# A change to a kernel

A Trainium2 kernel in raw Bass. Each change is traced through the code before it is run; then its result is given, and at the end why.

## The inputs

From the reference program:

~~~python
kernel_name = 'mk_macaron_d2_jaxref_r8_ac9f55'
~~~

The reference program's inputs, by name, type and shape:

~~~text
L0_attn_x: float32 [8, 256, 128]
L0_attn_W_f: float32 [384, 128]
L0_attn_b_f: float32 [384]
L0_attn_W_down: float32 [128, 192]
L0_ffn_W_router: float32 [8, 128]
L0_ffn_W_gate: float32 [8, 512, 128]
L0_ffn_W_up: float32 [8, 512, 128]
L0_ffn_W_down: float32 [8, 128, 512]
L1_attn_Wq: float32 [128, 128]
L1_attn_bq: float32 [128]
L1_attn_Wk: float32 [128, 128]
L1_attn_bk: float32 [128]
L1_attn_Wv: float32 [128, 128]
L1_attn_bv: float32 [128]
L1_attn_Wo: float32 [128, 128]
L1_attn_bo: float32 [128]
L1_ffn_Wg: float32 [16, 128]
L1_ffn_W1: float32 [16, 128, 128]
L1_ffn_b1: float32 [16, 128]
L1_ffn_W2: float32 [16, 128, 128]
L1_ffn_b2: float32 [16, 128]
L1_ffn_W3: float32 [16, 128, 128]
L1_ffn_b3: float32 [16, 128]
~~~

## The kernel

This version passes the check below. Parts that the changes do not touch are left out, as marked.

~~~python
from contextlib import ExitStack
import numpy as np
import concourse.bass as bass
import concourse.mybir as mybir
P = 128
TOK = 2048
SEQ = 256
CH = 4
CT = TOK // CH
TI = CT // P
NB = CT // SEQ
D = 128
E0, F0, FB = 8, 512, 4
E1 = 16
GR = 4
H, HD = 16, 8
HG = 4
EH = 192
MROW = 28
SCALE = 1.0 / float(np.sqrt(np.float32(HD)))
EPS = 1e-5
S0N, S1N = E0 * FB, E1
LAG = 4
C_ID, C_IOTA, C_TRI, C_MLQ, C_MLK, C_POW, C_EPS = 0, 128, 144, 160, 161, 162, 166
C_MASK1, C_MASK2, C_END = 170, 298, 426
JOBS = [("F1", c) for c in range(CH)] + [("F2", c) for c in range(CH)] \
     + [("G1", c) for c in range(CH)] + [("G2", c) for c in range(CH)]
def job_of(stage, c):
    return JOBS.index((stage, c))
def first_step(j):
    return S0N * min(j, 8) + S1N * max(j - 8, 0)
def steps(j):
    return S0N if j < 8 else S1N
def norm_pieces(stage, c):
    return [(n, stage, c) for n in ("ln_stats", "ln_rstd", "ln_scale", "ln_transpose", "ln_hi", "ln_lo")]
def weigh_pieces(stage, c):
    names = ["route_logits"]
    names += ["f_top", "f_gap", "f_places", "f_gates"] if stage[0] == "F" else \
        ["g_exp", "g_sigmoid", "g_groups", "g_choose", "g_top", "g_places", "g_weights"]
    return [(n, stage, c) for n in names + ["route_transpose", "route_out"]]
def route_pieces(stage, c):
    return norm_pieces(stage, c) + weigh_pieces(stage, c)
def attention_pieces(c):
    units = NB * HG
    out = []
    for i in range(2 * HG):
        out += [("att_qk", c, i)] + ([("att_qk_hi", c, i - 1), ("att_qk_split", c, i - 1)] if i else [])
    out += [("att_v", c, 0), ("att_qk_hi", c, 2 * HG - 1), ("att_qk_split", c, 2 * HG - 1), ("att_v_out", c, 0)]
    out += [("att_keys", c, 0)]
    for p in range(3):
        out += [("att_max", c, 0, p), ("att_max_out", c, 0, p)]
    out += [("att_keys", c, 1), ("att_shift", c, 0), ("att_shift_out", c, 0)]
    tail = []
    for u in range(units):
        more = u + 1 < units
        body = [("att_exp", c, u, 0)]
        for p in range(3):
            body += [("att_max", c, u + 1, p)] * more + [("att_exp_out", c, u, p)]
            body += [("att_exp", c, u, p + 1)] * (p < 2) + [("att_max_out", c, u + 1, p)] * more
        body += [("att_keys", c, u + 2)] * (u + 2 < units)
        body += [("att_shift", c, u + 1), ("att_shift_out", c, u + 1)] * more
        if tail:
            mixed = []
            for k, piece in enumerate(body):
                mixed.append(piece)
                mixed += tail[k * len(tail) // len(body):(k + 1) * len(tail) // len(body)]
            body, tail = mixed, []
        out += body + [("att_pv", c, u), ("att_pv_out", c, u)]
        if (u + 1) % HG == 0:
            b = u // HG
            if b + 1 < NB:
                out += [("att_v", c, b + 1), ("att_v_out", c, b + 1)]
            for t in range(SEQ // P):
                tail += [(n, c, b, t) for n in ("att_gather", "att_norm", "att_turn", "att_turn_out", "att_out", "att_add")]
    return out + tail
def side_pieces(j):
    out = []
    if j < 3:
        out += route_pieces("F1", j + 1)
    if j == 0:
        return out
    stage, c = JOBS[j - 1]
    out += [("post_transpose", j - 1, 0), ("post_add", j - 1, 0)]
    if stage == "F1":
        out += norm_pieces("A", c)
        for k in range(2):
            out += [(n, c, k) for n in ("rec_project", "rec_gates", "rec_input", "rec_scan")]
        out += [("rec_down", c, 0), ("rec_add", c, 0)]
        out += route_pieces("F2", c)
    elif stage == "F2":
        out += route_pieces("G1", c)
    elif stage == "G1":
        out += norm_pieces("B", c) + attention_pieces(c) + route_pieces("G2", c)
    return out
NORMS = [("F1", 0)] + [(p[1], p[2]) for j in range(len(JOBS)) for p in side_pieces(j) if p[0] == "ln_stats"]
ROUTES = [x for x in NORMS if x[0] in ("F1", "F2", "G1", "G2")]
def build(nc, x_d, const_d, wf_d, wg_d, ws_d, wa_d, wfd_d, wo_d, bf_d, b13_d, b2_d, aug_d, bv_d, bo_d, out_d):
    f32, f32r, bf16, u32 = mybir.dt.float32, mybir.dt.float32r, mybir.dt.bfloat16, mybir.dt.uint32
    ALU, ACT, AX = mybir.AluOpType, mybir.ActivationFunctionType, mybir.AxisListType
    ctx = ExitStack()
    with ctx:
        def sb(name, shape, dt=f32):
            return ctx.enter_context(nc.sbuf_tensor(name, shape, dt))
        def ps(name):
            return ctx.enter_context(nc.psum_tensor(name, [P, 512], f32))
        def sem(name):
            return ctx.enter_context(nc.semaphore(name))
        x = sb("x", [P, CH * TI, D])
        w_hi = sb("w_hi", [P, E0, 3 * F0], f32r)
        w_lo = sb("w_lo", [P, E0, 3 * F0], f32r)
        ws_hi = sb("ws_hi", [P, 536], f32r)
        ws_lo = sb("ws_lo", [P, 536], f32r)
        arena = sb("arena", [P, 2, 1536])
# ... lines 114 to 136 left out
        bf_half = sb("bf_half", [P, 4])
# ... lines 138 to 164 left out
        den = sb("den", [P, TI])
        rec = arena[:, :, :].rearrange("p a n -> p (a n)")
        r_a, r_z, r_g = (rec[:, i * CT:(i + 1) * CT] for i in range(3))
        r_h = [rec[:, (3 + k) * CT:(4 + k) * CT] for k in range(2)]
        prob = rec[:, 0:3 * CT]
        o_pad = rec[:, 3 * CT:5 * CT].rearrange("p (g t) -> p g t", g=HG)
        wh = w_hi[:, 4:8, :].rearrange("p a n -> p (a n)")
        wl = w_lo[:, 4:8, :].rearrange("p a n -> p (a n)")
# ... lines 173 to 179 left out
        w_scr = nc.dram_tensor("w_scr", (len(JOBS), E1, CT), f32, kind="Internal").ap()
        pg = [ps(f"pg{i}") for i in range(2)]
        pu = [ps(f"pu{i}") for i in range(2)]
        pacc = ps("pacc")
        pa, pb, pc = ps("pa"), ps("pb"), ps("pc")
        consts_in, smalls_in, x_in = sem("consts_in"), sem("smalls_in"), [sem(f"x_in{i}") for i in range(CH)]
        staged = [sem(f"staged{i}") for i in range(2)]
        w_split = sem("w_split")
        ws_split = sem("ws_split")
        setup_dve = sem("setup_dve")
        dve_chain, pool_chain = sem("dve_chain"), sem("pool_chain")
        gate_mm, up_mm, down_mm = sem("gate_mm"), sem("up_mm"), sem("down_mm")
        silu_done, weighted, hid_done, hi_done, lo_done = (
            sem(n) for n in ("silu_done", "weighted", "hid_done", "hi_done", "lo_done"))
        wbc_in = [sem(f"wbc_in{i}") for i in range(4)]
        wTm_in, b2_mm = sem("wTm_in"), sem("b2_mm")
        y_out, y_turned, x_added = sem("y_out"), sem("y_turned"), sem("x_added")
        ln_mv, ln_rs, ln_nrm, ln_T, ln_hi, ln_lo = (
            sem(n) for n in ("ln_mv", "ln_rs", "ln_nrm", "ln_T", "ln_hi", "ln_lo"))
        lg_mm, lg_read, lg_act, act_exp, w_tm, wT_mm, wT_out, w_stored = (
            sem(n) for n in ("lg_mm", "lg_read", "lg_act", "act_exp", "w_tm", "wT_mm", "wT_out", "w_stored"))
        rec_mm, rec_sig, rec_h, rec_y, rec_x = (sem(n) for n in ("rec_mm", "rec_sig", "rec_h", "rec_y", "rec_x"))
        qk_mm, qk_rd, qk_res = sem("qk_mm"), sem("qk_rd"), sem("qk_res")
        v_mm, v_out = sem("v_mm"), sem("v_out")
        k_zero, k_apart = sem("k_zero"), sem("k_apart")
        s1_mm, s1_max, m_T, q_shift, s2_mm, s2_exp, pv_mm, pv_out = (
            sem(n) for n in ("s1_mm", "s1_max", "m_T", "q_shift", "s2_mm", "s2_exp", "pv_mm", "pv_out"))
        o_T, o_nrm, o_T2, o_T2out, att_y, att_x = (
            sem(n) for n in ("o_T", "o_nrm", "o_T2", "o_T2out", "att_y", "att_x"))
        stored = sem("stored")
        block = ctx.enter_context(nc.Block())
        smalls = [(wfd[:, :, :], wfd_d), (wo[:, :], wo_d), (bf[:, :], bf_d), (b13[:, :, :], b13_d), (b2[:, :], b2_d),
                  (bv[:, :], bv_d.to_broadcast([P, D])), (bo[:, :], bo_d)]
        def nth_norm(stage, c):
            return NORMS.index((stage, c)) + 1
        def nth_route(stage, c):
            return ROUTES.index((stage, c)) + 1
        def norm_target(stage, c):
            if stage in ("A", "B"):
                return a_hi[:, :], a_lo[:, :]
            return n_hi[:, c * CT:(c + 1) * CT], n_lo[:, c * CT:(c + 1) * CT]
        def x_ready(eng, stage, c):
            if stage == "F1":
                eng.wait_ge(x_in[c], 16)
            elif stage == "F2":
                eng.wait_ge(rec_x, c + 1)
            elif stage == "G2":
                eng.wait_ge(att_x, 4 * (c + 1))
            else:
                eng.wait_ge(x_added, {"A": 0, "G1": 4, "B": 8}[stage] + c + 1)
        def place(j):
            pieces = side_pieces(j)
            skip = 3 * (LAG + 1) if j else 0
            at = {}
            for k, piece in enumerate(pieces):
                at.setdefault(skip + k * (3 * steps(j) - skip) // len(pieces), []).append(piece)
            return at
        placed = [place(j) for j in range(len(JOBS))]
        def pieces_at(j, i, subs):
            return [piece for s in subs for piece in placed[j].get(3 * i + s, [])]
        @block.tensor
        def _(pe):
            def mm3(out, lh, ll, rh, rl, start=True, stop=True):
                nc.tensor.matmul(out, lh, rh, start=start, stop=False)
                nc.tensor.matmul(out, lh, rl, start=False, stop=False)
                return nc.tensor.matmul(out, ll, rh, start=False, stop=stop)
            reader = {"pa": None, "pb": None, "pc": None}
            def take(bank):
                if reader[bank] is not None:
                    pe.wait_ge(*reader[bank])
            def ln_transpose(stage, c):
                n = nth_norm(stage, c)
                pe.wait_ge(ln_nrm, n)
                take("pa")
                for t in range(TI):
                    last = nc.tensor.transpose(pa[:, t * P:(t + 1) * P], nrm[:, t, :], ident)
                last.then_inc(ln_T, 1)
                reader["pa"] = (ln_lo, n)
            def route_logits(stage, c):
                n = nth_norm(stage, c)
                e, off = (E0, 512) if stage[0] == "F" else (E1, 520)
                pe.wait_ge(ln_hi, n)
                pe.wait_ge(ln_lo, n)
                take("pb")
                for t in range(TI):
                    s = slice(c * CT + t * P, c * CT + (t + 1) * P)
                    last = mm3(pb[:, t * e:(t + 1) * e], n_hi[:, s], n_lo[:, s], ws_hi[:, off:off + e], ws_lo[:, off:off + e])
                last.then_inc(lg_mm, 1)
                reader["pb"] = (lg_read, nth_route(stage, c))
            def route_transpose(stage, c):
                n = nth_route(stage, c)
                e = E0 if stage[0] == "F" else E1
                pe.wait_ge(w_tm, n)
                take("pb")
                for t in range(TI):
                    last = nc.tensor.transpose(pb[0:e, t * P:(t + 1) * P], wtm[:, t, 0:e], ident)
                last.then_inc(wT_mm, 1)
                reader["pb"] = (wT_out, n)
            def post_transpose(j, _):
                pe.wait_ge(y_out, j + 1)
                take("pc")
                for t in range(TI):
                    last = nc.tensor.transpose(pc[:, t * P:(t + 1) * P], y_fm[:, t * P:(t + 1) * P], ident)
                last.then_inc(y_turned, 1)
                reader["pc"] = (x_added, j + 1)
            def rec_project(c, k):
                pe.wait_ge(ln_hi, nth_norm("A", c))
                pe.wait_ge(ln_lo, nth_norm("A", c))
                for i, (name, bank) in enumerate((("pa", pa), ("pb", pb))):
                    take(name)
                    o = (2 * k + i) * P
                    last = mm3(bank[:, :], ws_hi[:, o:o + P], ws_lo[:, o:o + P], a_hi[:, :], a_lo[:, :])
                    reader[name] = (rec_sig, 3 * (2 * c + k) + 2) if i == 0 else (rec_h, 2 * c + k + 1)
                last.then_inc(rec_mm, 1)
            def rec_down(c, _):
                pe.wait_ge(rec_h, 2 * (c + 1))
                take("pc")
                for t in range(TI):
                    s = slice(t * P, (t + 1) * P)
                    nc.tensor.matmul(pc[:, s], r_h[0][:, s], wfd[:, 0, :], start=True, stop=False)
                    last = nc.tensor.matmul(pc[:, s], r_h[1][0:EH - P, s], wfd[0:EH - P, 1, :], start=False, stop=True)
                last.then_inc(rec_y, 1)
                reader["pc"] = (rec_x, c + 1)
            def att_qk(c, i):
                if i == 0:
                    pe.wait_ge(ln_hi, nth_norm("B", c))
                    pe.wait_ge(ln_lo, nth_norm("B", c))
                    pe.wait_ge(w_split, E0 + 6)
                g, what = i // 2, i % 2
                name, bank = (("pa", pa), ("pb", pb))[what]
                take(name)
                o = (what * HG + g) * P
                mm3(bank[:, :], wa_hi[:, o:o + P], wa_lo[:, o:o + P], a_hi[:, :], a_lo[:, :], stop=False)
                nc.tensor.matmul(bank[:, :], aug_hi[:, o:o + P], pos_r, start=False, stop=False)
                nc.tensor.matmul(bank[:, :], aug_lo[:, o:o + P], pos_r, start=False, stop=True).then_inc(qk_mm, 1)
                reader[name] = (qk_res, 8 * c + i + 1)
            def att_v(c, b):
                take("pc")
                for t in range(SEQ // P):
                    s = slice(b * SEQ + t * P, b * SEQ + (t + 1) * P)
                    last = mm3(pc[:, t * P:(t + 1) * P], a_hi[:, s], a_lo[:, s], wa_hi[:, 1024:1152], wa_lo[:, 1024:1152])
                last.then_inc(v_mm, 1)
                reader["pc"] = (v_out, 2 * c + b + 1)
            def att_max(c, u, p):
                b, g = divmod(u, HG)
                nth = 3 * (8 * c + u) + p
                name, bank = "pa", pa
                if p == 0:
                    pe.wait_ge(k_apart, 2 * (8 * c + u + 1))
                take(name)
                heads = range(4) if p == 0 else range(2 * p - 2, 2 * p)
                w = P if p == 0 else SEQ
                for i, h in enumerate(heads):
                    t0 = b * SEQ + (0 if p == 0 else P)
                    nc.tensor.matmul(bank[:, i * w:(i + 1) * w], q_r[:, g, t0:t0 + P],
                                     k_one[:, u % 2, h, 0:w], start=True, stop=False)
                    last = nc.tensor.matmul(bank[:, (i + 1) * w - P:(i + 1) * w], ident_b[:, :], mask1_b[:, :],
                                            start=False, stop=True)
                last.then_inc(s1_mm, 1)
                reader[name] = (s1_max, nth + 1)
            def att_shift(c, u):
                pe.wait_ge(s1_max, 3 * (8 * c + u + 1))
                take("pb")
                for t in range(SEQ // P):
                    last = nc.tensor.transpose(pb[:, t * P:(t + 1) * P], mpad[:, t, :], ident)
                last.then_inc(m_T, 1)
                reader["pb"] = (q_shift, 8 * c + u + 1)
            def att_exp(c, u, p):
                b, g = divmod(u, HG)
                nth = 3 * (8 * c + u) + p
                name, bank = "pb", pb
                if p == 0:
                    pe.wait_ge(q_shift, 8 * c + u + 1)
                take(name)
                heads = range(4) if p == 2 else range(2 * p, 2 * p + 2)
                w = P if p == 2 else SEQ
                for i, h in enumerate(heads):
                    s0 = P if p == 2 else 0
                    nc.tensor.matmul(bank[:, i * w:(i + 1) * w], k_one[:, u % 2, h, s0:s0 + P],
                                     qs_r[:, u % 2, SEQ - w:SEQ], start=True, stop=False)
                    last = nc.tensor.matmul(bank[:, i * w:i * w + P], ident_b[:, :], mask2_b[:, :],
                                            start=False, stop=True)
                last.then_inc(s2_mm, 1)
                reader[name] = (s2_exp, nth + 1)
            def att_pv(c, u):
                b, g = divmod(u, HG)
                pe.wait_ge(s2_exp, 3 * (8 * c + u + 1))
                if g == 0:
                    pe.wait_ge(v_out, 2 * c + b + 1)
                take("pc")
                for h in range(4):
# ... lines 371 to 376 left out
                reader["pc"] = (pv_out, 8 * c + u + 1)
            def att_gather(c, b, t):
                k = 2 * (2 * c + b) + t
                pe.wait_ge(pv_out, 4 * (2 * c + b + 1))
                take("pc")
                for g in range(HG):
                    last = nc.tensor.transpose(pc[:, g * P:(g + 1) * P], o_pad[:, g, t * P:(t + 1) * P], ident)
                last.then_inc(o_T, 1)
                reader["pc"] = (o_nrm, k + 1)
            def att_turn(c, b, t):
                k = 2 * (2 * c + b) + t
                take("pc")
                nc.tensor.transpose(pc[:, 0:P], o_tm[:, :, :].rearrange("p h d -> p (h d)"), ident).then_inc(o_T2, 1)
                reader["pc"] = (o_T2out, k + 1)
            def att_out(c, b, t):
                k = 2 * (2 * c + b) + t
                take("pc")
                nc.tensor.matmul(pc[:, 0:P], o_fm[:, :], wo[:, :], start=True, stop=False)
                nc.tensor.matmul(pc[:, 0:P], ones_row[:, :], bo[:, :], start=False, stop=True).then_inc(att_y, 1)
                reader["pc"] = (att_x, k + 1)
# ... lines 397 to 400 left out
            def run(j, i, sub):
                for name, *args in pieces_at(j, i, [sub]):
                    if name in mine:
                        mine[name](*args)
            def weights(j, i):
                if j < 8:
                    e, f = divmod(i, FB)
                    part = lambda w, k: w[:, e, k * F0 + f * P:k * F0 + (f + 1) * P]
                    return [(part(w_hi, k), part(w_lo, k)) for k in range(3)], e + 1
                q, r = divmod(i, 4)
                part = lambda w, k: w[:, q, r * 3 * P + k * P:r * 3 * P + (k + 1) * P]
                return [(part(w_hi, k), part(w_lo, k)) for k in range(3)], E0 + q + 1
            def down(n):
                j = n // S0N if n < 8 * S0N else 8 + (n - 8 * S0N) // S1N
                i = n - first_step(j)
                if i == 0 and j:
                    pe.wait_ge(y_out, j)
                first = i == 0
                if first and j >= 8:
                    pe.wait_ge(wTm_in, 16 * (j - 7))
                    nc.tensor.matmul(pacc[:, :], b2[:, :], wTm[:, :], start=True, stop=False).then_inc(b2_mm, 1)
                    first = False
                w, _ = weights(j, i)
                pe.wait_ge(lo_done, n + 1)
                mm3(pacc[:, :], w[2][0], w[2][1], h_hi[:, n % 4, :], h_lo[:, n % 4, :], start=first,
                    stop=i == steps(j) - 1).then_inc(down_mm, 1)
            pe.wait_ge(consts_in, 16)
            pe.wait_ge(ws_split, 1)
            pe.wait_ge(setup_dve, 1)
            for name, *args in route_pieces("F1", 0):
                if name in mine:
                    mine[name](*args)
            for j in range(len(JOBS)):
                c = JOBS[j][1]
                s = slice(c * CT, (c + 1) * CT)
                pe.wait_ge(ln_lo, nth_norm(*JOBS[j]))
                for i in range(steps(j)):
                    n = first_step(j) + i
                    w, split = weights(j, i)
                    pe.wait_ge(w_split, split)
                    if n >= 2:
                        pe.wait_ge(silu_done, n - 1)
                    mm3(pg[n % 2][:, :], *w[0], n_hi[:, s], n_lo[:, s]).then_inc(gate_mm, 1)
                    run(j, i, 0)
                    if n >= 2:
                        pe.wait_ge(hid_done, n - 1)
                    mm3(pu[n % 2][:, :], *w[1], n_hi[:, s], n_lo[:, s]).then_inc(up_mm, 1)
                    run(j, i, 1)
# ... lines 449 to 456 left out
        def _(act):
            def ln_hi_part(stage, c):
                n = nth_norm(stage, c)
                act.wait_ge(ln_T, n)
                nc.scalar.activation(norm_target(stage, c)[0], pa[:, :], ACT.Copy).then_inc(ln_hi, 1)
            def f_gap(stage, c):
                act.wait_ge(lg_act, nth_route(stage, c))
                nc.scalar.activation(egap[:, :], gap[:, :], ACT.Exp).then_inc(act_exp, 1)
            def g_exp(stage, c):
                act.wait_ge(lg_mm, nth_route(stage, c))
                nc.scalar.activation(lg[:, :, :], pb[:, 0:TI * E1].rearrange("p (t e) -> p t e", t=TI), ACT.Exp,
                                     scale=-1.0).then_inc(lg_read, 1)
            def route_out(stage, c):
                n = nth_route(stage, c)
                e = E0 if stage[0] == "F" else E1
                act.wait_ge(wT_mm, n)
                if n > 1:
                    act.wait_ge(w_stored, 16 * (n - 1))
                nc.scalar.activation(wT[0:e, :], pb[0:e, :], ACT.Copy).then_inc(wT_out, 1)
                act.wait_ge(wT_out, n)
                act.dma_start(w_scr[job_of(stage, c), 0:e, :], wT[0:e, :]).then_inc(w_stored, 16)
            def rec_gates(c, k):
                m = 2 * c + k
                act.wait_ge(rec_mm, m + 1)
                if m:
                    act.wait_ge(rec_h, m)
                else:
                    act.wait_ge(w_split, E0)
                nc.scalar.activation(r_a, pa[:, :], ACT.Sigmoid, bias=bf_neg[:, 2 * k:2 * k + 1],
                                     scale=-1.0).then_inc(rec_sig, 1)
                nc.scalar.activation(r_z, pa[:, :], ACT.Sigmoid, bias=bf[:, 2 * k:2 * k + 1]).then_inc(rec_sig, 1)
                nc.scalar.activation(r_g, pb[:, :], ACT.Sigmoid, bias=bf[:, 2 * k + 1:2 * k + 2]).then_inc(rec_sig, 1)
            def att_qk_hi(c, i):
                g, what = i // 2, i % 2
                act.wait_ge(qk_mm, 8 * c + i + 1)
                nth = 8 * c + i
                if nth >= 2:
                    act.wait_ge(qk_res, nth - 1)
                nc.scalar.activation(qk_hi[:, i % 2, :], (pa, pb)[what][:, :], ACT.Copy).then_inc(qk_rd, 1)
            def att_keys(c, u):
                b, g = divmod(u, HG)
                act.wait_ge(qk_res, 8 * c + 2 * g + 2)
                act.wait_ge(k_zero, 1)
                if 8 * c + u >= 2:
                    act.wait_ge(s2_mm, 3 * (8 * c + u - 1))
                for h in (0, 1):
                    r = slice(32 * h, 32 * h + 32)
                    last = nc.scalar.activation(k_one[r, u % 2, h, :], k_r[r, g, b * SEQ:(b + 1) * SEQ].bitcast(f32), ACT.Copy)
                last.then_inc(k_apart, 1)
            def att_exp_out(c, u, p):
                nth = 3 * (8 * c + u) + p
                bank = pb
                act.wait_ge(s2_mm, nth + 1)
                if p == 0 and 8 * c + u:
                    act.wait_ge(pv_mm, 8 * c + u)
                nc.scalar.activation(prob[:, p * CT:(p + 1) * CT], bank[:, :], ACT.Exp, scale=SCALE).then_inc(s2_exp, 1)
            def att_pv_out(c, u):
                g = u % HG
                act.wait_ge(pv_mm, 8 * c + u + 1)
                if g == 0 and 8 * c + u:
                    act.wait_ge(o_T, 2 * ((8 * c + u) // HG))
                nc.scalar.activation(o_pad[:, g, :], pc[:, 0:SEQ], ACT.Copy).then_inc(pv_out, 1)
            def att_turn_out(c, b, t):
                k = 2 * (2 * c + b) + t
                act.wait_ge(o_T2, k + 1)
                if k:
                    act.wait_ge(att_y, k)
                nc.scalar.activation(o_fm[:, :], pc[:, 0:P], ACT.Copy).then_inc(o_T2out, 1)
            mine = dict(ln_hi=ln_hi_part, f_gap=f_gap, g_exp=g_exp, route_out=route_out, rec_gates=rec_gates,
                        att_qk_hi=att_qk_hi, att_keys=att_keys, att_exp_out=att_exp_out, att_pv_out=att_pv_out,
                        att_turn_out=att_turn_out)
            def round_hidden(n):
                act.wait_ge(weighted, n + 1)
                if n >= 4:
                    act.wait_ge(down_mm, n - 3)
                nc.scalar.activation(h_hi[:, n % 4, :], hid[:, n % 4, :], ACT.Copy).then_inc(hi_done, 1)
            def take_sum(j):
                act.wait_ge(down_mm, first_step(j + 1))
                if j:
                    act.wait_ge(y_turned, j)
                nc.scalar.activation(y_fm[:, :], pacc[:, :], ACT.Copy).then_inc(y_out, 1)
            act.wait_ge(smalls_in, 16 * len(smalls))
            for name, *args in route_pieces("F1", 0):
                if name in mine:
                    mine[name](*args)
            for j in range(len(JOBS)):
                for i in range(steps(j)):
                    n = first_step(j) + i
# ... lines 545 to 560 left out
        def _(pool):
            chain = [0]
            def link(ins):
                chain[0] += 1
                ins.then_inc(pool_chain, 1)
                pool.wait_ge(pool_chain, chain[0])
            def ln_rstd(stage, c):
                n = nth_norm(stage, c)
                pool.wait_ge(ln_mv, n)
                link(nc.gpsimd.tensor_tensor(rstd[:, :], mv[:, :, 1], const[:, C_EPS:C_EPS + TI], ALU.add))
                nc.gpsimd.tensor_tensor(rstd[:, :], rstd[:, :], const[:, C_POW:C_POW + TI], ALU.pow).then_inc(ln_rs, 1)
            mine = dict(ln_rstd=ln_rstd)
            def run(j, i, subs):
                for name, *args in pieces_at(j, i, subs):
                    if name in mine:
                        mine[name](*args)
            pool.wait_ge(consts_in, 16)
            for name, *args in route_pieces("F1", 0):
                if name in mine:
                    mine[name](*args)
            for j in range(len(JOBS)):
                for i in range(steps(j)):
                    n = first_step(j) + i
                    run(j, i, (0,))
                    pool.wait_ge(hid_done, n + 1)
                    if j < 8:
                        load = n // FB
                    else:
                        load = 8 * E0 + (n - 8 * S0N)
                    pool.wait_ge(wbc_in[load % 4], 16 * (load // 4 + 1))
                    nc.gpsimd.tensor_tensor(hid[:, n % 4, :], hid[:, n % 4, :], wbc[:, load % 4, :],
                                            ALU.mult).then_inc(weighted, 1)
                    run(j, i, (1, 2))
        @block.vector
        def _(dve):
            chain = [0]
            def link(ins):
                chain[0] += 1
                ins.then_inc(dve_chain, 1)
                dve.wait_ge(dve_chain, chain[0])
            tt, ts = nc.vector.tensor_tensor, nc.vector.tensor_scalar
            def ln_stats(stage, c):
                n = nth_norm(stage, c)
                x_ready(dve, stage, c)
                if n > 1:
                    dve.wait_ge(ln_rs, n - 1)
                for t in range(TI):
                    last = nc.vector.bn_stats(stats[:, t, :], x[:, c * TI + t, :])
                link(last)
                for t in range(TI):
                    last = nc.vector.bn_aggr(mv[:, t, :], stats[:, t, :])
                last.then_inc(ln_mv, 1)
            def ln_scale(stage, c):
                n = nth_norm(stage, c)
                dve.wait_ge(ln_rs, n)
                dve.wait_ge(ln_mv, n)
                if n > 1:
                    dve.wait_ge(ln_T, n - 1)
                for t in range(TI):
                    last = ts(nrm[:, t, :], x[:, c * TI + t, :], mv[:, t, 0:1], rstd[:, t:t + 1], ALU.subtract, ALU.mult)
                last.then_inc(ln_nrm, 1)
            def ln_lo_part(stage, c):
                n = nth_norm(stage, c)
                dve.wait_ge(ln_hi, n)
                hi, lo = norm_target(stage, c)
                tt(lo, pa[:, :], hi.bitcast(f32), ALU.subtract).then_inc(ln_lo, 1)
            def top_of(values, e):
                for t in range(TI):
                    last = nc.vector.max(top[:, t, :], values[:, t, 0:e])
                link(last)
                for t in range(TI):
                    last = nc.vector.max_index(topi[:, t, :], top[:, t, :], values[:, t, 0:e])
                link(last)
                link(nc.vector.tensor_copy(topf[:, :, :], topi[:, :, :]))
            def places(e, k):
                iota = const[:, C_IOTA:C_IOTA + e].unsqueeze(1).unsqueeze(3).to_broadcast([P, TI, e, k])
                want = topf[:, :, 0:k].unsqueeze(2).to_broadcast([P, TI, e, k])
                link(tt(hot[:, :, 0:e, 0:k], iota, want, ALU.is_equal))
            def f_top(stage, c):
                n = nth_route(stage, c)
                dve.wait_ge(lg_mm, n)
                nc.vector.tensor_copy(lg[:, :, 0:E0], pb[:, 0:TI * E0].rearrange("p (t e) -> p t e", t=TI)).then_inc(lg_read, 1)
                dve.wait_ge(lg_read, n)
                top_of(lg, E0)
                tt(gap[:, :], top[:, :, 1], top[:, :, 0], ALU.subtract).then_inc(lg_act, 1)
            def f_places(stage, c):
                places(E0, 2)
            def f_gates(stage, c):
                n = nth_route(stage, c)
                dve.wait_ge(act_exp, n)
                link(ts(den[:, :], egap[:, :], 1.0, None, ALU.add))
                link(nc.vector.reciprocal(gk[:, :, 0], den[:, :]))
                link(tt(gk[:, :, 1], gk[:, :, 0], egap[:, :], ALU.mult))
                link(tt(hot[:, :, 0:E0, 0:2], hot[:, :, 0:E0, 0:2],
                        gk[:, :, :].unsqueeze(2).to_broadcast([P, TI, E0, 2]), ALU.mult))
                if n > 1:
                    dve.wait_ge(wT_mm, n - 1)
                nc.vector.tensor_reduce(wtm[:, :, 0:E0], hot[:, :, 0:E0, 0:2], AX.X, ALU.add).then_inc(w_tm, 1)
            def g_sigmoid(stage, c):
                n = nth_route(stage, c)
                dve.wait_ge(lg_read, n)
                link(ts(lg[:, :, :], lg[:, :, :], 1.0, None, ALU.add))
                link(nc.vector.reciprocal(sc[:, :, :], lg[:, :, :]))
            s4 = sc[:, :, :].rearrange("p t (g e) -> p t g e", g=GR)
            m4 = lg[:, :, :].rearrange("p t (g e) -> p t g e", g=GR)
            def g_groups(stage, c):
                link(nc.vector.tensor_reduce(gmax[:, :, :], s4, AX.X, ALU.max))
                other = gmax[:, :, :].unsqueeze(2).to_broadcast([P, TI, GR, GR])
                own = gmax[:, :, :].unsqueeze(3).to_broadcast([P, TI, GR, GR])
                before = const[:, C_TRI:C_TRI + GR * GR].rearrange("p (a b) -> p a b", a=GR).unsqueeze(1) \
                    .to_broadcast([P, TI, GR, GR])
                link(tt(gcmp[:, :, :, :], other, own, ALU.is_gt))
                link(tt(gcmq[:, :, :, :], other, own, ALU.is_equal))
                link(tt(gcmq[:, :, :, :], gcmq[:, :, :, :], before, ALU.mult))
                link(tt(gcmp[:, :, :, :], gcmp[:, :, :, :], gcmq[:, :, :, :], ALU.add))
            def g_choose(stage, c):
                link(nc.vector.tensor_reduce(gsel[:, :, :], gcmp[:, :, :, :], AX.X, ALU.add))
                link(ts(gsel[:, :, :], gsel[:, :, :], 1.5, None, ALU.is_lt))
                link(ts(gsel1[:, :, :], gsel[:, :, :], 1.0, None, ALU.subtract))
                link(tt(m4, s4, gsel[:, :, :].unsqueeze(3).to_broadcast([P, TI, GR, 4]), ALU.mult))
                link(tt(m4, m4, gsel1[:, :, :].unsqueeze(3).to_broadcast([P, TI, GR, 4]), ALU.add))
            def g_top(stage, c):
                top_of(lg, E1)
            def g_places(stage, c):
                places(E1, 4)
            def g_weights(stage, c):
                n = nth_route(stage, c)
                link(nc.vector.tensor_reduce(lg[:, :, :], hot[:, :, :, :], AX.X, ALU.add))
                link(tt(sc[:, :, :], sc[:, :, :], lg[:, :, :], ALU.mult))
                link(nc.vector.tensor_reduce(den[:, :], sc[:, :, :], AX.X, ALU.add))
                link(nc.vector.reciprocal(gap[:, :], den[:, :]))
                link(ts(gap[:, :], gap[:, :], 2.5, None, ALU.mult))
                dve.wait_ge(wT_mm, n - 1)
                tt(wtm[:, :, :], sc[:, :, :], gap[:, :].unsqueeze(2).to_broadcast([P, TI, E1]), ALU.mult).then_inc(w_tm, 1)
            def post_add(j, _):
                c = JOBS[j][1]
                dve.wait_ge(y_turned, j + 1)
                xs = x[:, c * TI:(c + 1) * TI, :].rearrange("p t d -> p (t d)")
                nc.vector.scalar_tensor_tensor(xs, pc[:, :], 0.5, xs, ALU.mult, ALU.add).then_inc(x_added, 1)
            def rec_input(c, k):
                m = 2 * c + k
                dve.wait_ge(rec_sig, 3 * (m + 1))
                link(nc.vector.scalar_tensor_tensor(r_g, pb[:, :], bf_half[:, 2 * k + 1:2 * k + 2], r_g, ALU.add, ALU.max))
                link(tt(r_g, r_g, r_z, ALU.mult))
            def rec_scan(c, k):
                if c:
                    dve.wait_ge(rec_y, c)
                for b in range(NB):
                    s = slice(b * SEQ, (b + 1) * SEQ)
                    last = nc.vector.tensor_tensor_scan(r_h[k][:, s], r_a[:, s], r_g[:, s], 0.5, ALU.mult, ALU.add)
                last.then_inc(rec_h, 1)
            def rec_add(c, _):
                dve.wait_ge(rec_y, c + 1)
                xs = x[:, c * TI:(c + 1) * TI, :].rearrange("p t d -> p (t d)")
                tt(xs, pc[:, :], xs, ALU.add).then_inc(rec_x, 1)
            def att_qk_split(c, i):
                g, what = i // 2, i % 2
                dve.wait_ge(qk_rd, 8 * c + i + 1)
                if c:
                    dve.wait_ge(pv_mm, 8 * c)
                ml = const[:, (C_MLQ, C_MLK)[what]:(C_MLQ, C_MLK)[what] + 1]
                nc.vector.scalar_tensor_tensor((q_r, k_r)[what][:, g, :], qk_hi[:, i % 2, :].bitcast(f32), ml,
                                               (pa, pb)[what][:, :], ALU.mult, ALU.add).then_inc(qk_res, 1)
            def att_v_out(c, b):
                dve.wait_ge(v_mm, 2 * c + b + 1)
                if 2 * c + b:
                    dve.wait_ge(pv_mm, 4 * (2 * c + b))
                for t in range(SEQ // P):
                    last = tt(vpad[:, t, :, 0:HD], pc[:, t * P:(t + 1) * P].rearrange("p (h d) -> p h d", h=H),
                              bv[:, :].rearrange("p (h d) -> p h d", h=H), ALU.add)
                last.then_inc(v_out, 1)
            def att_keys(c, u):
                b, g = divmod(u, HG)
                dve.wait_ge(qk_res, 8 * c + 2 * g + 2)
                dve.wait_ge(k_zero, 1)
                if 8 * c + u >= 2:
                    dve.wait_ge(s2_mm, 3 * (8 * c + u - 1))
                for h in (2, 3):
                    r = slice(32 * h, 32 * h + 32)
                    last = nc.vector.tensor_copy(k_one[r, u % 2, h, :], k_r[r, g, b * SEQ:(b + 1) * SEQ])
                last.then_inc(k_apart, 1)
            def att_max_out(c, u, p):
                nth = 3 * (8 * c + u) + p
                bank = pa
                dve.wait_ge(s1_mm, nth + 1)
                if p == 0 and 8 * c + u:
                    dve.wait_ge(m_T, 8 * c + u)
                k, w = (4, P) if p == 0 else (2, SEQ)
                h0 = 0 if p < 2 else 2
                out = mpad[:, min(p, 1), :].rearrange("p (h r) -> p h r", r=32)[:, h0:h0 + k, MROW]
                nc.vector.tensor_reduce(out, bank[:, :].rearrange("p (h w) -> p h w", w=w), AX.X, ALU.max,
                                        negate=True).then_inc(s1_max, 1)
            def att_shift_out(c, u):
                b, g = divmod(u, HG)
                dve.wait_ge(m_T, 8 * c + u + 1)
                if 8 * c + u >= 2:
                    dve.wait_ge(s2_mm, 3 * (8 * c + u - 1))
                tt(qs_r[:, u % 2, :], pb[:, 0:SEQ], q_r[:, g, b * SEQ:(b + 1) * SEQ].bitcast(f32), ALU.add).then_inc(q_shift, 1)
            def att_norm(c, b, t):
                k = 2 * (2 * c + b) + t
                dve.wait_ge(o_T, k + 1)
                heads = pc[:, :].rearrange("p (h r) -> p h r", r=32)
                link(nc.vector.reciprocal(rden[:, :], heads[:, :, HD]))
                if k:
                    dve.wait_ge(o_T2, k)
                tt(o_tm[:, :, :], heads[:, :, 0:HD], rden[:, :].unsqueeze(2).to_broadcast([P, H, HD]), ALU.mult).then_inc(o_nrm, 1)
            def att_add(c, b, t):
                k = 2 * (2 * c + b) + t
                dve.wait_ge(att_y, k + 1)
                xs = x[:, c * TI + 2 * b + t, :]
                tt(xs, pc[:, 0:P], xs, ALU.add).then_inc(att_x, 1)
            mine = dict(ln_stats=ln_stats, ln_scale=ln_scale, ln_lo=ln_lo_part, f_top=f_top, f_places=f_places,
                        f_gates=f_gates, g_sigmoid=g_sigmoid, g_groups=g_groups, g_choose=g_choose, g_top=g_top,
                        g_places=g_places, g_weights=g_weights, post_add=post_add, rec_input=rec_input,
                        rec_scan=rec_scan, rec_add=rec_add, att_qk_split=att_qk_split, att_v_out=att_v_out,
                        att_keys=att_keys, att_max_out=att_max_out, att_shift_out=att_shift_out,
                        att_norm=att_norm, att_add=att_add)
            def run(j, i, subs):
                for name, *args in pieces_at(j, i, subs):
                    if name in mine:
                        mine[name](*args)
            def split_block(k, hi, lo, width):
                dve.wait_ge(staged[k % 2], 16 * (k // 2 + 1))
                src = arena[:, k % 2, 0:width]
                link(nc.vector.tensor_copy(hi, src))
                tt(lo, src, hi.bitcast(f32), ALU.subtract).then_inc(w_split, 1)
            dve.wait_ge(consts_in, 16)
            dve.wait_ge(smalls_in, 16 * len(smalls))
            nc.vector.tensor_copy(ident_b[:, :], ident)
            nc.vector.tensor_copy(mask1_b[:, :], const[:, C_MASK1:C_MASK1 + P])
# ... lines 791 to 794 left out
            nc.vector.memset(mpad[:, :, :], 0.0)
            nc.vector.memset(k_one[:, :, :, :].bitcast(f32), 0.0).then_inc(k_zero, 1)
            link(nc.vector.memset(ones_row[:, :], 1.0))
            nc.vector.memset(vpad[:, :, :, HD:HD + 1], 1.0).then_inc(setup_dve, 1)
# ... lines 799 to 821 left out
            def rest_of_hidden(n):
                dve.wait_ge(hi_done, n + 1)
                tt(h_lo[:, n % 4, :], hid[:, n % 4, :], h_hi[:, n % 4, :].bitcast(f32), ALU.subtract).then_inc(lo_done, 1)
            split_block(1, w_hi[:, 0, :], w_lo[:, 0, :], 3 * F0)
            for j in range(len(JOBS)):
                for i in range(steps(j)):
# ... lines 828 to 835 left out
                    else:
                        nc.vector.scalar_tensor_tensor(hid[:, n % 4, :], pu[n % 2][:, :], b13[:, 1, i:i + 1],
                                                       gate[:, n % 2, :], ALU.add, ALU.mult).then_inc(hid_done, 1)
                    run(j, i, (1, 2))
                    if n >= 2:
# ... lines 841 to 846 left out
        def _(sp):
            def load_x(c):
                sp.dma_start(x[:, c * TI:(c + 1) * TI, :],
                             x_d[c * CT:(c + 1) * CT, :].rearrange("(t p) d -> p t d", p=P)).then_inc(x_in[c], 16)
            def stage(k):
                if k == 2:
                    sp.wait_ge(ws_split, 1)
                if k >= 3:
                    sp.wait_ge(w_split, k - 2)
                if k == E0 + 1:
                    sp.wait_ge(rec_y, CH)
                src = ws_d if k == 0 else wf_d[k - 1] if k <= E0 else wg_d[k - E0 - 1] if k < E0 + 5 \
                    else wa_d if k == E0 + 5 else aug_d
                sp.dma_start(arena[0:src.shape[0], k % 2, 0:src.shape[1]], src).then_inc(staged[k % 2], 16)
            def store(j):
                c = JOBS[j][1]
                sp.wait_ge(x_added, j + 1)
                sp.dma_start(out_d[c * CT:(c + 1) * CT, :].rearrange("(t p) d -> p t d", p=P),
                             x[:, c * TI:(c + 1) * TI, :]).then_inc(stored, 16)
            sp.dma_start(const[:, :], const_d).then_inc(consts_in, 16)
            load_x(0)
            stage(0)
            for dst, src in smalls:
                sp.dma_start(dst, src).then_inc(smalls_in, 16)
            stage(1)
            stage(2)
            for c in range(1, CH):
                load_x(c)
            load = 0
            for j in range(len(JOBS)):
                sp.wait_ge(w_stored, 16 * nth_route(*JOBS[j]))
                if j >= 8:
                    if j > 8:
                        sp.wait_ge(b2_mm, j - 8)
                    sp.dma_start(wTm[:, :], w_scr[j]).then_inc(wTm_in, 16)
                for e in range(E0 if j < 8 else E1):
                    if load >= 4:
                        old = load - 4
                        done = FB * (old + 1) if old < 8 * E0 else 8 * S0N + old - 8 * E0 + 1
                        sp.wait_ge(weighted, done)
                    sp.dma_start(wbc[:, load % 4, :], w_scr[j, e:e + 1, :].to_broadcast([P, CT])).then_inc(wbc_in[load % 4], 16)
                    load += 1
                    if j == 0 and e + 3 <= E0:
                        stage(e + 3)
                    if j == 7 and e in (0, 1):
                        stage(E0 + 1 + e)
                    if j == 7 and e in (4, 5):
                        stage(E0 - 1 + e)
                    if j == 8 and e in (0, 1):
                        stage(E0 + 5 + e)
                if j >= 13:
                    store(j - 1)
            store(len(JOBS) - 1)
            sp.wait_ge(stored, 16 * CH)
def _constants():
    c = np.zeros((P, C_END), np.float32)
# ... lines 903 to 914 left out
def _by_head(w):
    lead = w.shape[:-1]
    out = np.zeros(lead + (HG, 4, 4, HD), np.float32)
    out[..., 0:3, :] = w.reshape(lead + (HG, 4, 1, HD))
    return out.reshape(lead + (HG * P,))
def _added_rows(bq, bk):
    aug = np.zeros((2, 2, HG, 4, 32), np.float32)
    aug[0, 0] = _by_head(bq).reshape(HG, 4, 32)
    aug[0, 1] = _by_head(bk).reshape(HG, 4, 32)
    slope = (np.float32(2.0 ** (-8.0 / H)) ** np.arange(1, H + 1, dtype=np.float32)).reshape(HG, 4)
    slope = slope * np.sqrt(np.float32(HD))
    aug[0, 0, :, :, 24] = aug[0, 0, :, :, 25] = slope
    aug[1, 1, :, :, 24:26] = 1.0
    aug[1, 0, :, :, 26] = aug[1, 0, :, :, 27] = -slope
    aug[0, 1, :, :, 26:MROW + 1] = 1.0
    return aug.reshape(2, -1)
def kernel(**inputs):
# ... lines 932 to 951 left out
    pos = np.stack([np.ones(CT, np.float32), np.tile(np.arange(SEQ, dtype=np.float32), NB)])
# ... lines 953 to 960 left out
    for name, a in arrays.items():
        feed[f"in_{name}"] = np.ascontiguousarray(a)
        args.append(nc.dram_tensor(f"in_{name}", a.shape, mybir.dt.from_np(a.dtype), kind="ExternalInput").ap())
    args.append(nc.dram_tensor("out_x", (TOK, D), mybir.dt.float32, kind="ExternalOutput").ap())
# ... lines 965 to 968 left out
~~~

## The check

Each version is built for the chip and then run in the instruction-level simulator with its race detector on. The run must end, and the outputs must be finite and agree with the reference within bounds. A version can fail by a data race, a semaphore race, a deadlock, NaN or inf, wrong values, a read of memory that it has not written, or a refusal by the build. The simulator fills memory that was never written with NaN and refuses most reads of bytes that still belong to an earlier tile.

## Change 1, to the kernel above

~~~diff
--- before.py
+++ after.py
@@ -73,26 +73,61 @@
             for t in range(SEQ // P):
                 tail += [(n, c, b, t) for n in ("att_gather", "att_norm", "att_turn", "att_turn_out", "att_out", "att_add")]
     return out + tail
-def side_pieces(j):
-    out = []
-    if j < 3:
-        out += route_pieces("F1", j + 1)
+def lanes(j):
+    done = (LAG + 1) / steps(j)
+    post = [("post_transpose", j - 1, 0), ("post_add", j - 1, 0)]
     if j == 0:
+        return [(0, 1, route_pieces("F1", 1) + route_pieces("F1", 2))]
+    if j <= 4:
+        c = j - 1
+        early = ("F1", 3) if j == 1 else ("F2", j - 2)
+        rec = [(n, c, k) for k in range(2) for n in ("rec_project", "rec_gates", "rec_input", "rec_scan")]
+        return [(0, done, norm_pieces(*early)), (done, 1, weigh_pieces(*early)),
+                (done, 1, post + norm_pieces("A", c) + rec + [("rec_down", c, 0), ("rec_add", c, 0)])]
+    if j == 5:
+        return [(0, .45, route_pieces("F2", 3)), (done, .45, post), (.45, 1, route_pieces("G1", 0))]
+    if j <= 8:
+        return [(done, 1, post + route_pieces("G1", j - 5))]
+    if j == 9:
+        return [(done, 1, post + norm_pieces("B", 0))]
+    if j <= 13:
+        c = j - 10
+        out = [(0, 1, attention_pieces(c)), (done, done + .05, post)]
+        if c:
+            out += [(done + .05, .6, norm_pieces("G2", c - 1)), (.6, 1, weigh_pieces("G2", c - 1))]
+        if c < CH - 1:
+            out += [(.6, 1, norm_pieces("B", c + 1))]
         return out
-    stage, c = JOBS[j - 1]
-    out += [("post_transpose", j - 1, 0), ("post_add", j - 1, 0)]
-    if stage == "F1":
-        out += norm_pieces("A", c)
-        for k in range(2):
-            out += [(n, c, k) for n in ("rec_project", "rec_gates", "rec_input", "rec_scan")]
-        out += [("rec_down", c, 0), ("rec_add", c, 0)]
-        out += route_pieces("F2", c)
-    elif stage == "F2":
-        out += route_pieces("G1", c)
-    elif stage == "G1":
-        out += norm_pieces("B", c) + attention_pieces(c) + route_pieces("G2", c)
+    if j == 14:
+        return [(0, .9, route_pieces("G2", 3)), (done, .9, post)]
+    return [(done, 1, post)]
+FILLS = dict(ln_transpose="a", route_logits="b", route_transpose="b", post_transpose="c", rec_project="ab",
+             rec_down="c", att_qk="ab", att_v="c", att_max="a", att_shift="b", att_exp="b", att_pv="c",
+             att_gather="c", att_turn="c", att_out="c")
+FREES = dict(ln_lo="a", f_top="b", g_exp="b", route_out="b", post_add="c", rec_input="ab", rec_add="c",
+             att_qk_split="ab", att_v_out="c", att_max_out="a", att_shift_out="b", att_exp_out="b", att_pv_out="c",
+             att_norm="c", att_turn_out="c", att_add="c")
+def banks(table, piece):
+    found = table.get(piece[0], "")
+    return found[piece[2] % 2] if found and piece[0] in ("att_qk", "att_qk_split") else found
+def place(j):
+    total = 3 * steps(j)
+    queues = [[(total * (a + (b - a) * k / len(pieces)), piece) for k, piece in enumerate(pieces)]
+              for a, b, pieces in lanes(j)]
+    held, out, now = {}, {}, 0.0
+    while any(queues):
+        free = [(q[0][0], n) for n, q in enumerate(queues)
+                if q and all(held.get(x, n) == n for x in banks(FILLS, q[0][1]))]
+        where, n = min(free)
+        piece = queues[n].pop(0)[1]
+        now = max(now, where)
+        held.update((x, n) for x in banks(FILLS, piece))
+        for x in banks(FREES, piece):
+            held.pop(x, None)
+        out.setdefault(min(int(now), total - 1), []).append(piece)
     return out
-NORMS = [("F1", 0)] + [(p[1], p[2]) for j in range(len(JOBS)) for p in side_pieces(j) if p[0] == "ln_stats"]
+PLACED = [place(j) for j in range(len(JOBS))]
+NORMS = [("F1", 0)] + [(p[1], p[2]) for at in PLACED for g in sorted(at) for p in at[g] if p[0] == "ln_stats"]
 ROUTES = [x for x in NORMS if x[0] in ("F1", "F2", "G1", "G2")]
 def build(nc, x_d, const_d, wf_d, wg_d, ws_d, wa_d, wfd_d, wo_d, bf_d, b13_d, b2_d, aug_d, bv_d, bo_d, out_d):
     f32, f32r, bf16, u32 = mybir.dt.float32, mybir.dt.float32r, mybir.dt.bfloat16, mybir.dt.uint32
@@ -198,7 +233,7 @@
             sem(n) for n in ("ln_mv", "ln_rs", "ln_nrm", "ln_T", "ln_hi", "ln_lo"))
         lg_mm, lg_read, lg_act, act_exp, w_tm, wT_mm, wT_out, w_stored = (
             sem(n) for n in ("lg_mm", "lg_read", "lg_act", "act_exp", "w_tm", "wT_mm", "wT_out", "w_stored"))
-        rec_mm, rec_sig, rec_h, rec_y, rec_x = (sem(n) for n in ("rec_mm", "rec_sig", "rec_h", "rec_y", "rec_x"))
+        rec_mm, rec_sig, rec_read, rec_h, rec_y, rec_x = (sem(n) for n in ("rec_mm", "rec_sig", "rec_read", "rec_h", "rec_y", "rec_x"))
         qk_mm, qk_rd, qk_res = sem("qk_mm"), sem("qk_rd"), sem("qk_res")
         v_mm, v_out = sem("v_mm"), sem("v_out")
         k_zero, k_apart = sem("k_zero"), sem("k_apart")
@@ -227,16 +262,8 @@
                 eng.wait_ge(att_x, 4 * (c + 1))
             else:
                 eng.wait_ge(x_added, {"A": 0, "G1": 4, "B": 8}[stage] + c + 1)
-        def place(j):
-            pieces = side_pieces(j)
-            skip = 3 * (LAG + 1) if j else 0
-            at = {}
-            for k, piece in enumerate(pieces):
-                at.setdefault(skip + k * (3 * steps(j) - skip) // len(pieces), []).append(piece)
-            return at
-        placed = [place(j) for j in range(len(JOBS))]
         def pieces_at(j, i, subs):
-            return [piece for s in subs for piece in placed[j].get(3 * i + s, [])]
+            return [piece for s in subs for piece in PLACED[j].get(3 * i + s, [])]
         @block.tensor
         def _(pe):
             def mm3(out, lh, ll, rh, rl, start=True, stop=True):
@@ -289,7 +316,7 @@
                     take(name)
                     o = (2 * k + i) * P
                     last = mm3(bank[:, :], ws_hi[:, o:o + P], ws_lo[:, o:o + P], a_hi[:, :], a_lo[:, :])
-                    reader[name] = (rec_sig, 3 * (2 * c + k) + 2) if i == 0 else (rec_h, 2 * c + k + 1)
+                    reader[name] = (rec_sig, 3 * (2 * c + k) + 2) if i == 0 else (rec_read, 2 * c + k + 1)
                 last.then_inc(rec_mm, 1)
             def rec_down(c, _):
                 pe.wait_ge(rec_h, 2 * (c + 1))
@@ -700,7 +727,9 @@
             def rec_input(c, k):
                 m = 2 * c + k
                 dve.wait_ge(rec_sig, 3 * (m + 1))
-                link(nc.vector.scalar_tensor_tensor(r_g, pb[:, :], bf_half[:, 2 * k + 1:2 * k + 2], r_g, ALU.add, ALU.max))
+                nc.vector.scalar_tensor_tensor(r_g, pb[:, :], bf_half[:, 2 * k + 1:2 * k + 2], r_g, ALU.add,
+                                               ALU.max).then_inc(rec_read, 1)
+                dve.wait_ge(rec_read, m + 1)
                 link(tt(r_g, r_g, r_z, ALU.mult))
             def rec_scan(c, k):
                 if c:
~~~

### Trace

1. The diff, in order.
- `side_pieces` becomes `lanes(j)`: parallel piece lists, each with a fractional interval of the job. The work moves between jobs (F2 route of c to j=c+2, G1 to j=5..8, attention c to j=10+c, G2 c to j=11+c).
- `FILLS`/`FREES`/`banks` name the PSUM banks pa, pb, pc per piece.
- The new `place(j)` merges lanes into one sequence per job. `PLACED`, `NORMS` and `ROUTES` derive from it.
- A new semaphore `rec_read`. The old `place` inside `build` is removed, and `pieces_at` reads `PLACED`.
- `rec_project`: the reader of pb becomes `(rec_read, 2*c+k+1)` instead of `rec_h`.
- `rec_input`: the first op increments `rec_read` and is waited on, instead of going through `link`.

2. Does `place` terminate? A lane is blocked only by a bank held by another lane. Attention can hold a while wanting b (`att_max` u+1, `att_exp_out`, then `att_exp` p+1). The lane holding b is then `weigh_pieces`, whose next bank step (`g_exp` or `route_out`) frees b without asking for a. A norm lane holding a frees it at `ln_lo` without b. `rec_project` takes a and b together. No cycle of holders exists, so `free` is never empty.

3. Do counters match the order of pieces? `ln_T`, `ln_hi` and the others count by `NORMS`, taken from the order of `ln_stats`, so two norms must not interleave. j=1: total 96, done*96=15; the early norm lies at 0, 2.5, ..., 12.5, and the A norm begins after post, from 15. j=11: total 48; G2 norm from 17.4 in steps of 1.9, `ln_lo` at 26.9; the B norm starts at 28.8. Could attention's hold on a delay G2's `ln_transpose` (23.1) past 28.8? Each `att_max_out` frees a, and `min(free)` then prefers the lower position, so the delay is a few attention pieces of about 0.26 each. Norms stay sequential. j=5: F2 3 ends before .45, where G1 0 begins; j=0 is one lane.
Routes come out as F1 0..3, F2 0..3, G1 0..3, G2 0..3, so `nth_route` of job j is j+1 and `w_stored` waits are met in job order.

4. Is each route stored before its job? F1 1 and F1 2 at j=0, F1 3 at j=1, F2 0 (job 4) at j=2, F2 3 (job 7) at j=5, G1 0 (job 8) at j=5, G1 3 (job 11) at j=8, G2 0 (job 12) at j=11, G2 3 (job 15) at j=14. Each precedes its job.

5. Is x ready? F2 0 waits `rec_x` 1, from `rec_add(0)` at j=1. G1 0 waits `x_added` 5, from post of job 4 inside (done, .45) of j=5, before the .45 lane. B 1 at j=10 waits `x_added` 10, post of job 9 at 15..17.4, before 28.8. G2 0 at j=11 waits `att_x` 4, from attention 0 at j=10. G2 3 at j=14 waits 16, from j=13. All increments precede the waits.

6. n_hi slices: `(F2, 0)` rewrites slice 0 at j=2, job 0 read it earlier. G1 0 at j=5 follows job 4; G2 0 at j=11 follows job 8. `ln_hi_part` waits `ln_T`, issued on TensorE after those matmuls, and the Trainium skill's tensor-engine page has matmuls starting and completing in program order. The overwrite is ordered.

7. a_hi/a_lo: the B norm of c+1 now runs during attention c, whose `att_v(c, 1)` still reads a_hi. Counting: 36 pieces precede u=0, units 0..3 take 17 each, so `att_v(c, 1)` is piece 104 of 188, at 48*104/188 = 26.6. `ln_transpose` of B c+1 is at 28.8+9.6 = 38.4. If attention was blocked until G2's `ln_lo` (26.9), its lower positions still go first. So `att_v` comes earlier on TensorE, and `ln_hi` waits `ln_T`. `ln_lo_part` waits `ln_hi`. Closed.

8. Banks between lanes: does `reader` still name the last reader? In the merged sequence a bank is freed before another lane fills it, and `take` waits the recorded count: `ln_lo`, `lg_read`, `wT_out`, `s1_max`, `s2_exp`, `qk_res`. For pa after `rec_project`, `(rec_sig, 3m+2)` covers both reads of pa. For pb, ScalarE's third sigmoid is waited for by `rec_input` (`rec_sig` 3(m+1)), and `rec_read` m+1 fires after its own read. So no reader of pb is left out.

9. The earlier release: could `rec_project` of m+1 harm r_a, r_z or r_g? It writes PSUM only; `rec_gates` waits `rec_h` m before rewriting them. r_h is protected by `rec_down` and `rec_y`. `rec_input`'s second op reads r_g after `dve.wait_ge(rec_read, m + 1)`; first trip m=0 waits 1, last m=7 waits 8, with one incrementer. The operands are unchanged.

10. Route temporaries while rec or attention interleave: lg, hot, sc, gap, wtm belong to routes only. `g_exp` overwriting lg waits `lg_mm` n, which follows `route_transpose` n-1 on TensorE, hence `w_tm` n-1. Ordered.

11. Adjacent attentions: at j=11 `att_qk_split` rewrites q_r and k_r after `pv_mm` 8c; prob waits `pv_mm`, o_pad waits `o_T`, rden waits `o_T` and o_tm waits `o_T2`. The arena: rec ends at j=4, before stage 9's wait `rec_y` CH; `att_qk` waits `w_split` 14, so wa and aug have left the arena before prob is written.

12. Can engines deadlock? Each engine keeps the same subsequence, and slots hold several pieces as before. New is that jobs after the first have pieces in steps 0..4, where the old skip left none. Post starts at exactly 15. At step 4 TensorE's `down` waits `y_out` j, from `take_sum` on ScalarE. The order of `take_sum`, `run` and `down` in those steps is in left-out lines (449 to 456, 545 to 560). If ScalarE ran pieces of slot 14 before `take_sum` while TensorE ran theirs after that `down`, a cycle would arise; nothing printed shows this. `_constants`, `att_pv`, `kernel` and `more_weights` are also partly unseen.

13. Pool: `ln_rstd` in slot 0 runs before `hid_done`, in slots 1 and 2 after `weighted`; the DVE's printed `run(j, i, (1, 2))` follows its hid. Consistent with the producer order. One more semaphore stays below the 256 on the core, of which some are reserved.

14. Weighing: no printed line gives a fault. The riskiest new access is the B norm of c+1 overwriting a_hi during attention c, closed by `act.wait_ge(ln_T, n)` with `att_v(c, 1)` earlier on TensorE. The residual risk is a hang around `take_sum` in steps 3 and 4. The forecast is a pass.

Verdict before the run: it passes the check (chance of passing: 80 in 100).

### Result

The version failed with a semaphore race.

~~~text
SemaphoreRace: PE (I-4418) waits for semaphore $156 k_apart >= 2, which can be met by DVE (I-15042) (incremented it to 1), Activation (I-9897) (incremented it to 2) and also by Activation (I-9897) (incremented it to 2), Activation (I-9901) (incremented it to 3): on hardware the wait may pass after either.
~~~

## Trying a fix

No step of the trace examined `k_apart`. PE's wait for 2 is `att_max` of unit 0, which needs one increment from each engine's `att_keys`. In the reported run DVE I-15042 gave 1, Activation I-9897 gave 2 and Activation I-9901, by its order unit 1, gave 3. ScalarE's unit 1 call waits only for `qk_res` and `k_zero`, so both ScalarE increments could satisfy the wait before DVE finishes unit 0.

The new `place` puts the calls at 48*26/188 and 48*33/188, slots 6 and 8 of one step; the old one used slots 20 and 21, in different steps, likely separated by per-step waits. At later c, unit 1's `s2_mm` wait is equally too early. A repair must count each engine separately; that adds no ScalarE stall.

~~~diff
--- before.py
+++ after.py
@@ -237,5 +237,5 @@
         qk_mm, qk_rd, qk_res = sem("qk_mm"), sem("qk_rd"), sem("qk_res")
         v_mm, v_out = sem("v_mm"), sem("v_out")
-        k_zero, k_apart = sem("k_zero"), sem("k_apart")
+        k_zero, k_apart, k_apart_dve = sem("k_zero"), sem("k_apart"), sem("k_apart_dve")
         s1_mm, s1_max, m_T, q_shift, s2_mm, s2_exp, pv_mm, pv_out = (
             sem(n) for n in ("s1_mm", "s1_max", "m_T", "q_shift", "s2_mm", "s2_exp", "pv_mm", "pv_out"))
@@ -353,5 +353,6 @@
                 name, bank = "pa", pa
                 if p == 0:
-                    pe.wait_ge(k_apart, 2 * (8 * c + u + 1))
+                    pe.wait_ge(k_apart, 8 * c + u + 1)
+                    pe.wait_ge(k_apart_dve, 8 * c + u + 1)
                 take(name)
                 heads = range(4) if p == 0 else range(2 * p - 2, 2 * p)
@@ -768,5 +769,5 @@
                     r = slice(32 * h, 32 * h + 32)
                     last = nc.vector.tensor_copy(k_one[r, u % 2, h, :], k_r[r, g, b * SEQ:(b + 1) * SEQ])
-                last.then_inc(k_apart, 1)
+                last.then_inc(k_apart_dve, 1)
             def att_max_out(c, u, p):
                 nth = 3 * (8 * c + u) + p
~~~

Each semaphore now has one incrementing engine, once per unit, so a later increment follows the counted one in that engine's order. PE waits for 8*c+u+1 on both, so all four heads' keys are in place before `att_max`. Slot reuse of `k_one` still rests on `s2_mm`. The patch adds one semaphore and no new wait for ScalarE or DVE. The remaining risk is a second fault hidden by this one, perhaps around the unseen step order, so a pass is likely but not certain. Chance of passing: 77 in 100.

The patched version passed the check.

The run bears out the single-incrementer repair: each wait now names the engine it counts, so the patch cures the fault. It was not run on a chip. No overlap of the change is given up. "A repair must count each engine separately" is too strong: by the code, a ScalarE wait in `att_keys` on the previous unit's first `s1_mm` would also serve, at the price of more order. The step-order account rests on left-out lines.

## Why change 1 failed

A count does not say who incremented. An increment that a wait did not count is safe when it is ordered after the wait or after the increments counted; ScalarE's second was ordered after neither. Before the change, likely ScalarE's step 7 work needed a matmul issued behind that wait.

A chip is exposed too: engines order only through semaphores (Trainium skill, the big picture), so TensorE may read `k_one` partitions 64 to 127 before VectorE's copy. How far the output would move is not run; only the maximum used as a shift would be taken from wrong keys.

The trace in hindsight. Step 3 asked whether counters match the order of pieces, but only for the norm and route counters. Step 11 traced adjacent attentions through `pv_mm`, `o_T` and `w_split` and passed by the key copies. Step 12 assumed that "Each engine keeps the same subsequence, and slots hold several pieces as before" was enough. It is not for a semaphore with two incrementers, because one engine's own order does not hold it back against the other. Nor is each engine's order the old one: at j = 11, for example, the G2 route of chunk 0 is now merged into the attention of chunk 1.

The printed code showed the hazard: two `then_inc(k_apart, 1)` on different engines, one wait on the sum, and a guard that starts at the third unit and, for unit 1 of a later chunk, asks only for the chunks before. These lines also stand in the version before the change, which passed, so the new slots decide, together with ScalarE lines that are left out. Step 14's "no printed line gives a fault" is too strong: no printed line orders ScalarE's unit 1 increment after TensorE's wait or after VectorE's unit 0 increment. For TensorE's waits at u >= 1 the `s2_mm` wait closes the question. The hang feared in step 12 was not reported, and the patched version ran to the end. Two smaller slips had no part in the failure: step 1 lists G1 among the moved work, but its routes stood at j = 5 to 8 before as well, and step 12 gives early pieces to all jobs after the first, but jobs 6 to 9 and 15 have none in steps 0 to 4.

To carry over. When a change re-places work in a hand-synchronised schedule, list every semaphore that more than one engine or DMA increments and ask whether an increment that a wait does not count is ordered after neither that wait nor the increments it counts. Look above all where a run-ahead guard is skipped or asks only for work issued before the wait.
